# A change to a kernel

A Trainium2 kernel in raw Bass. Each change is traced through the code before it is run; then its result is given, and at the end why.

## The inputs

From the reference program:

~~~python
kernel_name = 'mk_pixart_seq_d1_seqx_r4_5fe24f'
~~~

The reference program's inputs, by name, type and shape:

~~~text
x: float32 [16, 256, 256]
cond_1024: float32 [16, 256]
ctx_1024: float32 [16, 256, 256]
L0_xcond_W_mod: float32 [256, 1536]
L0_xcond_b_mod: float32 [1536]
L0_xcond_W_qkv: float32 [256, 768]
L0_xcond_b_qkv: float32 [768]
L0_xcond_W_proj: float32 [256, 256]
L0_xcond_b_proj: float32 [256]
L0_xcond_W_qc: float32 [256, 256]
L0_xcond_b_qc: float32 [256]
L0_xcond_W_kvc: float32 [256, 512]
L0_xcond_b_kvc: float32 [512]
L0_xcond_W_cproj: float32 [256, 256]
L0_xcond_b_cproj: float32 [256]
L0_xcond_W_mlp1: float32 [256, 1024]
L0_xcond_b_mlp1: float32 [1024]
L0_xcond_W_mlp2: float32 [1024, 256]
L0_xcond_b_mlp2: float32 [256]
~~~

## The kernel

This version passes the check below. Parts that the changes do not touch are left out, as marked.

~~~python
import concourse.bass as bass
from concourse import mybir
from contextlib import ExitStack
fp32 = mybir.dt.float32
f32r = mybir.dt.float32r
ALU = mybir.AluOpType
ACT = mybir.ActivationFunctionType
AXIS = mybir.AxisListType
B, N, H, NH, MLP = 16, 256, 256, 16, 1024
HD = H // NH
CB = H // 128
NB = N // 128
FB = MLP // 128
PAIRS = NH // 2
EPS = 1e-6
SCALE = HD ** -0.5
HI, LO = 0, 1
PLAN = {
    "A": [("scan_x", 0, 0, 0), ("attend_y", -2, 0, 0),
          ("split_y1", -2, 0, 0),
          ("stats_c", -1, 0, 0),
          ("up0", -3, 0, 1), ("up1", -3, 0, 1),
          ("pv_x3", -1, 1, 1),
          ("max_y1", -2, 2, 2),
          ("norm_x1", -1, 2, 2),
          ("apply_c", -1, 3, 3),
          ("out_x", -1, 4, 4),
          ("stats_y", -1, 5, 5),
          ("T_c", -1, 5, 6),
          ("pv_y0", -2, 5, 6), ("up2", -3, 6, 7), ("up3", -3, 6, 7), ("apply_y", -1, 7, 7),
          ("split_x0", 0, 8, 8),
          ("k_y", -1, 8, 9), ("T_y", -1, 8, 9),
          ("pv_y1", -2, 9, 9), ("max_x0", 0, 9, 10),
          ("q_y", -1, 10, 11), ("v_x", 0, 12, 12),
          ("norm_y0", -2, 12, 13), ("pv_y2", -2, 13, 13)],
    "B": [("scan_y", -1, 0, 0), ("attend_x", 0, 0, 0),
          ("split_x1", 0, 0, 0),
          ("stats_x", 1, 0, 0),
          ("down0", -3, 0, 1),
          ("pv_y3", -2, 1, 1),
          ("max_x1", 0, 2, 2),
          ("norm_y1", -2, 2, 2), ("apply_x", 1, 3, 3),
          ("out_y", -2, 4, 4),
          ("stats_m", -2, 5, 5), ("pv_x0", 0, 5, 5),
          ("T_x", 1, 6, 6), ("apply_m", -2, 7, 7),
          ("k_x", 1, 8, 8), ("split_y0", -1, 8, 8),
          ("q_x", 1, 9, 9), ("T_m", -2, 9, 10),
          ("pv_x1", 0, 9, 9), ("max_y0", -1, 10, 11),
          ("v_y", -1, 11, 12),
          ("norm_x0", 0, 12, 13), ("pv_x2", 0, 13, 13), ("down1", -3, 14, 15)],
}
STAGES = [(name, shift) for section in "AB" for name, shift, _, _ in PLAN[section]]
RANK = {name: i for i, (name, _) in enumerate(STAGES)}
SHIFT = dict(STAGES)
FIRST, LAST = -1, B + 2
LOOP = (4, B - 1)
UPS = [f"up{u}" for u in range(FB // 2)]
ACT_USES = {n: 1 for n in ("T_y", "T_c", "q_y", "k_y", "T_x", "T_m", "q_x", "k_x", *UPS)}
BANK_USES = ACT_USES | {n: 1 for n in ("out_x", "max_x0", "max_x1", "v_x", "out_y", "max_y0", "max_y1", "v_y",
                                       "down0", "down1")}
SCANS = {"scan_x": NH, "scan_y": NH}
ATTENDS = {"attend_x": NH, "attend_y": NH}
GROUPS = {f"pv_{s}{g}": 1 for s in "xy" for g in range(4)}
HALVES = {f"norm_{s}{h}": 1 for s in "xy" for h in range(2)}
NORMS = {"stats_c": 1, "stats_y": 1, "stats_m": 1, "stats_x": 1}
LOADS = {"x": {"q_x": 12}, "y": {"q_y": 12}}
MAXIMA = {"split_x0": 1, "split_x1": 1, "split_y0": 1, "split_y1": 1}
ROWS = [{"max_x0": 2, "max_y0": 2}, {"max_x1": 2, "max_y1": 2}]
LINKS = {n: 1 for n in ("stats_c", "stats_y", "stats_x", "stats_m", "T_x", "T_m", *MAXIMA)}
def build(nc, x, cond, ctx_in, W_mod, b_mod, W_qkv, b_qkv, W_proj, b_proj, W_qc, b_qc, W_kvc, b_kvc,
          W_cproj, b_cproj, W_mlp1, b_mlp1, W_mlp2, b_mlp2, out):
    def before(per, t, stage):
        def at(step, clamp):
            total = 0
            for name, n in per.items():
                ran = step + SHIFT[name] + (1 if RANK[name] < RANK[stage] else 0)
                total += n * (min(max(ran, 0), B) if clamp else ran)
            return total
        if isinstance(t, int):
            return at(t, True)
        slope = at(1, False) - at(0, False)
        base = at(0, False)
        return t * slope + base if slope else base
    def bank_of(t, stage, use):
        return (before(BANK_USES, t if isinstance(t, int) else LOOP[0], stage) + use) % 2
    def wait(eng, sem, value):
        if not isinstance(value, int) or value > 0:
            eng.wait_ge(sem, value)
    def head_of(half, g, j):
        return (2 * (2 * half + g) + j // 2) + PAIRS * (j % 2)
    es = ExitStack()
    with es:
        def sb(name, shape, dt=fp32):
            return es.enter_context(nc.sbuf_tensor(name, shape, dt))
        def sem(name):
            return es.enter_context(nc.semaphore(name))
        def dram(name, shape, dt=fp32):
            return nc.dram_tensor(name, shape, dt, kind="Internal").ap()
        WT = sb("WT", [128, 2, 4 * 2048], f32r)
        def weight(start, blocks, cols):
            return [WT[:, part, start:start + blocks * cols].rearrange("p (c n) -> p c n", c=blocks)
                    for part in (HI, LO)]
        w_qkv = weight(0, CB, 3 * H)
        w_qc = weight(1536, CB, H)
        w_kvc = weight(2048, CB, 2 * H)
        w_proj = weight(3072, 2, H)
        w_cproj = weight(3584, 2, H)
        w_mlp1 = weight(4096, CB, MLP)
        w_mlp2 = weight(6144, FB, H)
        QS = {s: sb(f"QS_{s}", [128, PAIRS, N], f32r) for s in "xy"}
        KS = {s: sb(f"KS_{s}", [128, PAIRS, N], f32r) for s in "xy"}
        V = {s: sb(f"V_{s}", [128, NB, NH, 32]) for s in "xy"}
        P = sb("P", [128, 8, NB, N])
        SQ = sb("SQ", [128, 2, 2, N], f32r)
        SK = sb("SK", [128, 2, 2, N], f32r)
        xT_x = sb("xT_x", [128, 2, CB, N], f32r)
        xT_y = sb("xT_y", [128, 2, CB, N], f32r)
        xT_c = sb("xT_c", [128, 2, CB, N], f32r)
        xT_m = sb("xT_m", [128, 2, CB, N], f32r)
        HH = sb("HH", [128, 2, FB, N], f32r)
        HF = sb("HF", [128, 2, 2, N])
# ... lines 122 to 133 left out
        PT = sb("PT", [128, 2, 8, 32])
        PN = sb("PN", [128, 8, 2, HD])
        PO = sb("PO", [128, N])
        OT = sb("OT", [128, 2, 2, N], f32r)
        rsum = sb("rsum", [128, 2, 8])
        MX = sb("MX", [128, NB, 2, 2, PAIRS // 2])
        MH = sb("MH", [128, 2, NB, 2, 2, PAIRS // 2], f32r)
        MT = [sb(f"MT{i}", [NH, N], f32r) for i in range(2)]
# ... lines 142 to 169 left out
        scan_bank = [es.enter_context(nc.psum_tensor(f"scan{i}", [128, 512], fp32)) for i in range(2)]
        score_bank = [es.enter_context(nc.psum_tensor(f"score{i}", [128, 512], fp32)) for i in range(2)]
        pv_bank = [es.enter_context(nc.psum_tensor(f"pv{i}", [128, 512], fp32)) for i in range(2)]
        bank = [es.enter_context(nc.psum_tensor(f"bank{i}", [128, 512], fp32)) for i in range(2)]
# ... lines 174 to 201 left out
        s_exp = sem("s_exp")
        s_pv = sem("s_pv")
        s_pv_read = sem("s_pv_read")
        s_OT = sem("s_OT")
# ... lines 206 to 226 left out
            def turned(lo, hi):
                return (dst[:, lo:hi].rearrange("p (b d h) -> p b h d", d=HD, h=PAIRS // 2),
                        src[:, lo:hi].rearrange("p (b h d) -> p b h d", d=HD, h=PAIRS // 2))
            def plain(lo, hi):
                return dst[:, lo:hi], src[:, lo:hi]
# ... lines 232 to 238 left out
        def steps(eng, step):
            for t in range(FIRST, LOOP[0]):
                yield_step(step, t)
            with eng.Fori(LOOP[0], LOOP[1]) as t:
                step(t, lambda name: True)
            for t in range(LOOP[1], LAST + 1):
                yield_step(step, t)
        def yield_step(step, t):
            step(t, lambda name: 0 <= t + SHIFT[name] < B)
        def section(letter, t, has, slot, tasks, column=2):
            for s in range(NH):
                slot(s)
                for stage in PLAN[letter]:
                    name = stage[0]
                    if stage[column] == s and name in tasks and has(name):
                        tasks[name](t)
        MODC, QKVC, QCC, KVCC, MLPC = 0, 12, 18, 20, 24
        PARTS = ((HI, HI), (HI, LO), (LO, HI))
        @block.sync
        def _(sp):
# ... lines 259 to 270 left out
                sp.dma_start(dst[:, :], src.partition_broadcast(128)).then_inc(s_const, 16)
            def load_weights(i):
                if i < 2:
                    sp.wait_ge(s_mod, 2)
                else:
                    sp.wait_ge(s_weight_lo, i - 1)
                to = stage_w[:, (i % 2) * 2048:(i % 2 + 1) * 2048]
                if i == 0:
                    sp.dma_start(to[:, 0:1536].rearrange("p (c n) -> p c n", c=CB),
                                 W_qkv.rearrange("(c p) n -> p c n", p=128)).then_inc(s_weight[i], 16)
                    sp.dma_start(to[:, 1536:2048].rearrange("p (c n) -> p c n", c=CB),
                                 W_qc.rearrange("(c p) n -> p c n", p=128)).then_inc(s_weight[i], 16)
                elif i == 1:
                    sp.dma_start(to[:, 0:1024].rearrange("p (c n) -> p c n", c=CB),
                                 W_kvc.rearrange("(c p) n -> p c n", p=128)).then_inc(s_weight[i], 16)
                    for k, w in enumerate((W_proj, W_cproj)):
                        dst = to[:, 1024 + 512 * k:1536 + 512 * k].rearrange("p (c n) -> p c n", c=2)
                        for g in range(2):
                            for j in range(4):
                                row = 32 * j + HD * g
                                for half in range(2):
                                    head = head_of(half, g, j)
                                    sp.dma_start(dst[row:row + HD, half, :],
                                                 w[head * HD:(head + 1) * HD, :]).then_inc(s_weight[i], 16)
                elif i == 2:
                    sp.dma_start(to.rearrange("p (c n) -> p c n", c=CB),
                                 W_mlp1.rearrange("(c p) n -> p c n", p=128)).then_inc(s_weight[i], 16)
                else:
                    sp.dma_start(to.rearrange("p (c n) -> p c n", c=FB),
                                 W_mlp2.rearrange("(c p) n -> p c n", p=128)).then_inc(s_weight[i], 16)
            sp.wait_ge(s_modC, 1)
            sp.dma_start(d_mod.rearrange("b p k -> p b k"), mod_all[:, :, :]).then_inc(s_modD, 16)
            load_weights(0)
            sp.wait_ge(s_modC, 2)
            sp.dma_start(d_gate, gate_all).then_inc(s_modD, 16)
            sp.wait_ge(s_modD, 32)
            def stack(t, s, which, half):
                src, dst, parts = {"q": (SQ, QS[s], (HI, HI, LO)), "k": (SK, KS[s], (HI, LO, HI))}[which]
                if half == 0:
                    sp.wait_ge(s_bank_done, before(BANK_USES, t, f"{which}_{s}") + 1)
                for par in range(2):
                    for c, part in enumerate(parts):
                        row = 64 * par + HD * c
                        sp.dma_start(dst[row:row + HD, 4 * half:4 * half + 4, :].bitcast(fp32),
                                     src[64 * half:64 * half + 64, part, par, :].bitcast(fp32))\
                            .then_inc(s_load[s][half], 16)
            def second_halves(t, s, attend, has):
                wait(sp, s_score_full, before(ATTENDS, t, attend) + (NH if has(attend) else 0))
                stack(t, s, "k", 1)
                stack(t, s, "q", 1)
            def rows(t, s, half):
                sp.wait_ge(s_bank_done, before(BANK_USES, t, f"max_{s}{half}") + 1)
                for par in range(2):
                    row = 64 * par + 3 * HD
                    sp.dma_start(QS[s][row:row + 2, 4 * half:4 * half + 4, :].bitcast(fp32),
                                 MT[half][8 * par:8 * par + 8, :].bitcast(fp32)).then_inc(s_row[half], 16)
            def step(t, has):
                if has("down0"):
                    wait(sp, s_y, (t - 3) * 2)
                    sp.dma_start(gate_m[:, :], d_gate[t - 3, H:2 * H].partition_broadcast(128)).then_inc(s_gate_m, 16)
                if has("max_y1"):
                    rows(t, "y", 1)
                if has("T_m"):
                    sp.dma_start(mod_m[:, :], d_mod[t - 2, :, 4:8]).then_inc(s_modm, 16)
                if has("scan_x"):
                    wait(sp, s_x1, t)
                    sp.dma_start(gate_a[:, :], d_gate[t, 0:H].partition_broadcast(128)).then_inc(s_gate_a, 16)
                if has("scan_x"):
                    wait(sp, s_xn_c, t)
                    sp.dma_start(c_in[:, :, :], ctx_in[t].rearrange("(a p) c -> p a c", p=128)).then_inc(s_c, 16)
                if has("k_y"):
                    stack(t, "y", "k", 0)
                if has("max_x0"):
                    rows(t, "x", 0)
                if has("q_y"):
                    stack(t, "y", "q", 0)
                if has("stats_x"):
                    wait(sp, s_x_bias, t + 1)
                    sp.dma_start(x_in[:, :, :], x[t + 1].rearrange("(a p) c -> p a c", p=128)).then_inc(s_x, 16)
                    sp.dma_start(mod_x[:, :], d_mod[t + 1, :, 0:4]).then_inc(s_modx, 16)
                if isinstance(t, int) and t == FIRST:
                    load_weights(1)
                    load_weights(2)
                if has("q_y"):
                    second_halves(t, "y", "attend_y", has)
                if isinstance(t, int) and t == 0:
                    load_weights(3)
                if has("max_x1"):
                    rows(t, "x", 1)
                if has("k_x"):
                    stack(t, "x", "k", 0)
                    stack(t, "x", "q", 0)
                if has("max_y0"):
                    rows(t, "y", 0)
                if has("q_x"):
                    second_halves(t, "x", "attend_x", has)
                if has("down1"):
                    sp.wait_ge(s_y, (t - 3) * 2 + 2)
                    sp.dma_start(out[t - 3].rearrange("(a p) c -> p a c", p=128), y[:, :, :]).then_inc(s_out, 16)
            steps(sp, step)
            sp.wait_ge(s_out, 16 * B)
        @block.gpsimd
        def _(pool):
            nc.gpsimd.memset(ident[:, :], 0.0).then_inc(s_pool, 1)
            pool.wait_ge(s_pool, 1)
            nc.gpsimd.affine_select(out=ident[:, :], in_=ident[:, :], compare_op=ALU.not_equal, fill=1.0, base=0,
                                    pattern=[[-1, 128]], channel_multiplier=1).then_inc(s_ident, 1)
            nc.gpsimd.memset(V["x"][:, :, :, :], 1.0)
            nc.gpsimd.memset(V["y"][:, :, :, :], 1.0).then_inc(s_ident, 1)
            nc.gpsimd.memset(KS["x"][:, :, :].bitcast(fp32), 1.0)
            nc.gpsimd.memset(KS["y"][:, :, :].bitcast(fp32), 1.0).then_inc(s_ident, 1)
            nc.gpsimd.memset(eps[:, :], EPS)
            nc.gpsimd.memset(minus_half[:, :], -0.5).then_inc(s_ident, 1)
            pool.wait_ge(s_ident, 4)
            pool.wait_ge(s_const, 16 * 5)
            def deviation(t, stage, n):
                pool.wait_ge(s_mv, before(NORMS, t, stage) + 1)
                nc.gpsimd.tensor_tensor(var_eps[:, 0:n], mv[:, 0:n, 1], eps[:, 0:n], ALU.add).then_inc(s_eps, 1)
                pool.wait_ge(s_eps, before(NORMS, t, stage) + 1)
                nc.gpsimd.tensor_tensor(rstd[:, 0:n], var_eps[:, 0:n], minus_half[:, 0:n], ALU.pow).then_inc(s_rstd, 1)
            def hidden_low(t, u):
                pool.wait_ge(s_bank_done, before(BANK_USES, t, f"up{u}") + 1)
                nc.gpsimd.tensor_tensor(HH[:, LO, 2 * u:2 * u + 2, :], HF[:, u % 2, :, :],
                                        HH[:, HI, 2 * u:2 * u + 2, :].bitcast(fp32),
                                        ALU.subtract).then_inc(s_hidden_lo, 1)
            def step(t, has):
                if has("stats_c"):
                    deviation(t, "stats_c", 2)
                if has("up0"):
                    hidden_low(t, 0)
                    hidden_low(t, 1)
                if has("stats_y"):
                    deviation(t, "stats_y", 2)
                if has("up0"):
                    hidden_low(t, 2)
                    hidden_low(t, 3)
                if has("scan_x"):
                    pool.wait_ge(s_gate_a, t * 16 + 16)
                    nc.gpsimd.tensor_tensor(gb_a[:, :], gate_a[:, :], bc_proj[:, :], ALU.mult).then_inc(s_gb_a, 1)
                    pool.wait_ge(s_x, t * 16 + 16)
                    pool.wait_ge(s_gb_a, t + 1)
                    for a in range(NB):
                        last = nc.gpsimd.tensor_tensor(x_bias[:, a, :], x_in[:, a, :], gb_a[:, :], ALU.add)
                    last.then_inc(s_x_bias, 1)
                if has("up0"):
                    pool.wait_ge(s_gate_m, (t - 3) * 16 + 16)
                    nc.gpsimd.tensor_tensor(gb_m[:, :], gate_m[:, :], bc_mlp2[:, :], ALU.mult).then_inc(s_gb_m, 1)
                    pool.wait_ge(s_gb_m, t - 2)
                    for a in range(NB):
                        last = nc.gpsimd.tensor_tensor(x2_bias[:, a, :], x2[:, a, :], gb_m[:, :], ALU.add)
                    last.then_inc(s_x2_bias, 1)
                if has("stats_x"):
                    deviation(t, "stats_x", 2)
                if has("stats_m"):
                    deviation(t, "stats_m", 2)
                if has("stats_y"):
                    for a in range(NB):
                        last = nc.gpsimd.tensor_tensor(x1_bias[:, a, :], x1[:, a, :], bc_cproj[:, :], ALU.add)
                    last.then_inc(s_x1_bias, 1)
            steps(pool, step)
        @block.tensor
        def _(pe):
            pe.wait_ge(s_ident, 3)
            pe.wait_ge(s_small, 16 * 8)
            pe.wait_ge(s_bias_rows, 1)
            nc.tensor.transpose(scan_bank[0][:, 0:32], bias_rows, ident[0:32, 0:32])
            nc.tensor.transpose(scan_bank[0][:, 32:64], turned_rows, ident[0:32, 0:32])
            pe.wait_ge(s_silu, 1)
            for c in range(CB):
                last = nc.tensor.transpose(scan_bank[1][:, c * B:(c + 1) * B],
                                           cond_sb[:, 2, c * 128:(c + 1) * 128], ident[0:B, 0:B])
            last.then_inc(s_startT, 1)
            pe.wait_ge(s_startC, 1)
            pe.wait_ge(s_wmod, 16)
            wmod = P[:, :, :, :].rearrange("p a b c -> p (a b c)")[:, 0:CB * 6 * H].rearrange("p (c n) -> p c n", c=CB)
            for k, blk in enumerate((0, 1, 2, 3, 6, 7, 8, 9)):
                for c in range(CB):
                    last = nc.tensor.matmul(score_bank[0][:, k * B:(k + 1) * B], wmod[:, c, blk * 128:(blk + 1) * 128],
                                            silu_T[:, c, :], start=(c == 0), stop=(c == CB - 1))
            last.then_inc(s_mod, 1)
            for i in range(2):
                for c in range(CB):
                    last = nc.tensor.matmul(score_bank[1][0:B, i * H:(i + 1) * H], silu_T[:, c, :],
                                            wmod[:, c, (3 * i + 2) * H:(3 * i + 3) * H],
                                            start=(c == 0), stop=(c == CB - 1))
            last.then_inc(s_mod, 1)
            pe.wait_ge(s_modC, 2)
            def take(t, stage, use):
                wait(pe, s_bank_done, before(BANK_USES, t, stage) + use - 1)
                return bank[bank_of(t, stage, use)]
            def transposes(t, stage, use, src):
                to = take(t, stage, use)
                for c in range(CB):
                    for a in range(NB):
                        last = nc.tensor.transpose(to[:, c * N + a * 128:c * N + (a + 1) * 128],
                                                   src[:, a, c * 128:(c + 1) * 128], ident[:, :])
                last.then_inc(s_bank_full, 1)
            def columns(t, stage, use, w, xT, blocks):
                to = take(t, stage, use)
                for i, blk in enumerate(blocks):
                    n = 0
                    for c in range(CB):
                        for a, b in PARTS:
                            last = nc.tensor.matmul(to[:, i * N:(i + 1) * N], w[a][:, c, blk * 128:(blk + 1) * 128],
                                                    xT[:, b, c, :], start=(n == 0), stop=(n == 3 * CB - 1))
                            n += 1
                last.then_inc(s_bank_full, 1)
            def tokens(to, xT, w, c0, blocks, at, a):
                n = 0
                for c in range(blocks):
                    for i, j in PARTS:
                        last = nc.tensor.matmul(to[:, at:at + H], xT[:, i, c, a * 128:(a + 1) * 128],
                                                w[j][:, c, c0:c0 + H], start=(n == 0), stop=(n == 3 * blocks - 1))
                        n += 1
                return last
            def values(t, stage, w, c0, xT):
                to = take(t, stage, 0)
                for a in range(NB):
                    last = tokens(to, xT, w, c0, CB, a * H, a)
                last.then_inc(s_bank_full, 1)
            def maxima(t, stage, half):
                to = take(t, stage, 0)
                pe.wait_ge(s_max, before(MAXIMA, t, stage))
                for a in range(NB):
                    last = nc.tensor.transpose(to[0:NH, a * 128:(a + 1) * 128],
                                               MH[:, half, a, :, :, :].rearrange("p a b c -> p (a b c)").bitcast(fp32),
                                               ident[:, :])
                last.then_inc(s_bank_full, 1)
            def outputs(t, stage, w, attend):
                to = take(t, stage, 0)
                pe.wait_ge(s_OT, before(HALVES, t, f"norm_{attend}1") + 1)
                for a in range(NB):
                    last = tokens(to, OT, w, 0, 2, a * H, a)
                last.then_inc(s_bank_full, 1)
            def up(t, u):
                if u == 0:
                    pe.wait_ge(s_bank_done, before(BANK_USES, t - 1, "T_m") + 1)
                columns(t, f"up{u}", 0, w_mlp1, xT_m, (2 * u, 2 * u + 1))
            def down(t, a):
                if a == 0:
                    pe.wait_ge(s_hidden_lo, (t - 3) * 4 + 4)
                to = take(t, f"down{a}", 0)
                tokens(to, HH, w_mlp2, 0, FB, 0, a).then_inc(s_bank_full, 1)
            def transposed(t, stage, ready, count, src):
                pe.wait_ge(ready, count)
                transposes(t, stage, 0, src)
            def split_of(t, stage):
                pe.wait_ge(s_bank_done, before(BANK_USES, t, stage) + 1)
            def product(t, stage, after, w, xT, blocks):
                split_of(t, after)
                columns(t, stage, 0, w, xT, blocks)
            def weighted(t, s, grp):
                half, g = divmod(grp, 2)
                section_start = {"x3": "scan_x", "y3": "scan_y", "x": "scan_y", "y": "scan_x"}
                start = section_start[f"{s}3" if grp == 3 else s]
                pe.wait_ge(s_exp, before(ATTENDS, t, start) + (0 if grp == 3 else 4 * grp + 4))
                if g == 0:
                    later = t + 1 if (s, half) == ("x", 1) else t
                    wait(pe, s_pv_read, before(HALVES, later, f"norm_{s}{half}") - 1)
                for kb in range(NB):
                    for j in range(4):
                        last = nc.tensor.matmul(
                            pv_bank[half][32 * j:32 * j + 32, g * N:(g + 1) * N],
                            V[s][:, kb, head_of(half, g, j), :],
                            P[:, (4 * grp + j) % 8, kb, :], start=(kb == 0), stop=(kb == NB - 1))
                last.then_inc(s_pv, 1)
            tasks = {
                **{f"up{u}": lambda t, u=u: up(t, u) for u in range(FB // 2)},
                **{f"pv_{s}{g}": lambda t, s=s, g=g: weighted(t, s, g) for s in "xy" for g in range(4)},
                "v_x": lambda t: values(t, "v_x", w_qkv, 2 * H, xT_x),
                "v_y": lambda t: values(t, "v_y", w_kvc, H, xT_c),
                "out_x": lambda t: outputs(t, "out_x", w_proj, "x"),
                "T_y": lambda t: transposed(t, "T_y", s_xn_y, t, xn_a),
                "T_c": lambda t: transposed(t, "T_c", s_xn_c, t, xn_b),
                "q_y": lambda t: product(t, "q_y", "T_y", w_qc, xT_y, (0, 1)),
                "k_y": lambda t: product(t, "k_y", "T_c", w_kvc, xT_c, (0, 1)),
                "max_x0": lambda t: maxima(t, "max_x0", 0),
                "max_x1": lambda t: maxima(t, "max_x1", 1),
                "down0": lambda t: down(t, 0),
                "T_x": lambda t: transposed(t, "T_x", s_xn_x, t + 2, xn_b),
                "down1": lambda t: down(t, 1),
                "out_y": lambda t: outputs(t, "out_y", w_cproj, "y"),
                "T_m": lambda t: transposed(t, "T_m", s_xn_m, t - 1, xn_a),
                "q_x": lambda t: product(t, "q_x", "T_x", w_qkv, xT_x, (0, 1)),
                "k_x": lambda t: product(t, "k_x", "T_x", w_qkv, xT_x, (2, 3)),
                "max_y0": lambda t: maxima(t, "max_y0", 0),
                "max_y1": lambda t: maxima(t, "max_y1", 1),
            }
            def heads(letter, t, has, s1, s2):
                scan, attend = "scan_" + s1, "attend_" + s2
                scans = before(SCANS, t, scan)
                scores = before(ATTENDS, t, attend)
                def slot(s):
                    p, par = divmod(s, 2)
                    if has(scan):
                        if s % PAIRS == 0:
                            pe.wait_ge(s_load[s1][s // PAIRS], before(LOADS[s1], t, scan) * 16)
                        wait(pe, s_scan_done, scans + s - 1)
                        for a in range(NB):
                            last = nc.tensor.matmul(
# ... lines 571 to 573 left out
                        last.then_inc(s_scan_full, 1)
                    if has(attend):
                        if s % PAIRS == 0:
                            half = s // PAIRS
                            brought = before(ROWS[half], t, f"max_{s2}{half}") + 2 if half else \
                                before(ROWS[half], t, attend)
                            pe.wait_ge(s_row[half], brought * 16)
                        wait(pe, s_exp, scores + s - 1)
                        for kb in range(NB):
                            last = nc.tensor.matmul(
                                score_bank[s % 2][:, kb * N:(kb + 1) * N],
                                KS[s2][64 * par:64 * par + 3 * HD + 2, p, kb * 128:(kb + 1) * 128],
                                QS[s2][64 * par:64 * par + 3 * HD + 2, p, :], start=True, stop=True)
                        last.then_inc(s_score_full, 1)
                section(letter, t, has, slot, tasks)
            def step(t, has):
                if isinstance(t, int) and t == 1:
                    pe.wait_ge(s_weight_lo, 4)
                heads("A", t, has, "x", "y")
                if isinstance(t, int) and t == FIRST:
                    pe.wait_ge(s_weight_lo, 1)
                heads("B", t, has, "y", "x")
            steps(pe, step)
        @block.scalar
        def _(act):
            act.wait_ge(s_small, 16 * 8)
            nc.scalar.activation(cond_sb[:, 1, :], cond_sb[:, 0, :], ACT.Exp, scale=-1.0).then_inc(s_exp0, 1)
            def split_weights(i):
                act.wait_ge(s_weight[i], 16 * (2, 33, 1, 1)[i])
                for dst, src in weight_views(i, HI):
                    last = nc.scalar.activation(dst, src, ACT.Copy)
                last.then_inc(s_weight_hi, 1)
            split_weights(0)
            def full(t, stage, use=0):
                act.wait_ge(s_bank_full, before(BANK_USES, t, stage) + use + 1)
                return bank[bank_of(t, stage, use)]
            def copied(t, stage, dst):
                src = full(t, stage)
                nc.scalar.activation(dst[:, HI, :, :].rearrange("p c n -> p (c n)"), src[:, :],
                                     ACT.Copy).then_inc(s_bank_hi, 1)
            def modulated(t, stage, mod, loaded, count):
                act.wait_ge(loaded, count)
                src = full(t, stage)
                for c in range(CB):
                    last = nc.scalar.activation(xm[:, c, :], src[:, c * N:(c + 1) * N], ACT.Identity,
                                                bias=mod[:, c:c + 1], scale=mod[:, 2 + c:3 + c])
                last.then_inc(s_bank_hi, 1)
            def projected(t, stage, dst, col):
                if stage[0] == "k":
                    for s in "xy":
                        for half in range(2):
                            wait(act, s_load[s][half], before(LOADS[s], t, stage) * 16)
                src = full(t, stage)
                for i in range(2):
                    last = nc.scalar.activation(dst[:, HI, i, :], src[:, i * N:(i + 1) * N], ACT.Identity,
                                                bias=bias_cols[:, col + i:col + i + 1])
                last.then_inc(s_bank_hi, 1)
            def up(t, u):
                src = full(t, f"up{u}")
                wait(act, s_hidden_lo, (t - 3) * 4 + u - 1)
                for i in range(2):
                    col = MLPC + 2 * u + i
                    last = nc.scalar.activation(HF[:, u % 2, i, :], src[:, i * N:(i + 1) * N],
                                                ACT.Gelu_apprx_tanh, bias=bias_cols[:, col:col + 1])
                last.then_inc(s_bank_hi, 1)
            tasks = {
                **{f"up{u}": lambda t, u=u: up(t, u) for u in range(FB // 2)},
                "T_y": lambda t: copied(t, "T_y", xT_y),
                "T_c": lambda t: copied(t, "T_c", xT_c),
                "q_y": lambda t: projected(t, "q_y", SQ, 32 + QCC),
                "k_y": lambda t: projected(t, "k_y", SK, 32 + KVCC),
                "T_x": lambda t: modulated(t, "T_x", mod_x, s_modx, (t + 1) * 16 + 16),
                "T_m": lambda t: modulated(t, "T_m", mod_m, s_modm, (t - 2) * 16 + 16),
                "q_x": lambda t: projected(t, "q_x", SQ, 32 + QKVC),
                "k_x": lambda t: projected(t, "k_x", SK, 32 + QKVC + 2),
            }
            def heads(letter, t, has, attend):
                scores = before(ATTENDS, t, attend)
                def slot(s):
                    if has(attend):
                        act.wait_ge(s_score_full, scores + s + 1)
                        if s % 4 == 0:
                            wait(act, s_pv, before(GROUPS, t, attend) + s // 4)
                        nc.scalar.activation(P[:, s % 8, :, :].rearrange("p a n -> p (a n)"), score_bank[s % 2][:, :],
                                             ACT.Exp, scale=SCALE).then_inc(s_exp, 1)
                section(letter, t, has, slot, tasks)
            def step(t, has):
                if isinstance(t, int) and t == 0:
                    split_weights(1)
                heads("A", t, has, "attend_y")
                if isinstance(t, int) and t == 0:
                    split_weights(2)
                    split_weights(3)
                    act.wait_ge(s_weight_lo, 4)
                heads("B", t, has, "attend_x")
            steps(act, step)
        @block.vector
        def _(dve):
            nc.vector.memset(QS["x"][:, :, :].bitcast(fp32), 0.0)
            nc.vector.memset(QS["y"][:, :, :].bitcast(fp32), 0.0)
            dve.wait_ge(s_small, 16 * 8)
            nc.vector.tensor_copy(turned_rows.rearrange("p (b d h) -> p b h d", d=HD, h=PAIRS // 2),
                                  bias_rows.rearrange("p (b h d) -> p b h d", d=HD, h=PAIRS // 2))\
                .then_inc(s_bias_rows, 1)
            dve.wait_ge(s_exp0, 1)
            nc.vector.tensor_scalar_add(cond_sb[:, 2, :], cond_sb[:, 1, :], 1.0).then_inc(s_silu_part, 1)
            dve.wait_ge(s_silu_part, 1)
            nc.vector.reciprocal(cond_sb[:, 1, :], cond_sb[:, 2, :]).then_inc(s_silu_part, 1)
            dve.wait_ge(s_silu_part, 2)
            nc.vector.tensor_tensor(cond_sb[:, 2, :], cond_sb[:, 1, :], cond_sb[:, 0, :], ALU.mult).then_inc(s_silu, 1)
            dve.wait_ge(s_startT, 1)
            nc.vector.tensor_copy(bias_cols[:, :], scan_bank[0][:, 0:64])
            nc.vector.tensor_copy(silu_T[:, :, :].rearrange("p c b -> p (c b)"),
                                  scan_bank[1][:, 0:CB * B]).then_inc(s_startC, 1)
            dve.wait_ge(s_startC, 1)
            dve.wait_ge(s_mod, 1)
            for k, blk in enumerate((0, 1, 2, 3, 6, 7, 8, 9)):
                last = nc.vector.tensor_scalar(mod_all[:, :, k], score_bank[0][:, k * B:(k + 1) * B],
                                               bias_cols[:, blk:blk + 1], float(k % 4 // 2), ALU.add, ALU.add)
            last.then_inc(s_modC, 1)
            dve.wait_ge(s_mod, 2)
            dve.wait_ge(s_small, 16 * 8)
            nc.vector.tensor_tensor(gate_all, score_bank[1][0:B, :], gate_bias, ALU.add).then_inc(s_modC, 1)
            def split_weights(i):
                dve.wait_ge(s_weight_hi, i + 1)
                for (dst, src), (high, _) in zip(weight_views(i, LO), weight_views(i, HI)):
                    last = nc.vector.tensor_tensor(dst, src, high.bitcast(fp32), ALU.subtract)
                last.then_inc(s_weight_lo, 1)
            split_weights(0)
            dve.wait_ge(s_const, 16 * 5)
            dve.wait_ge(s_ident, 3)
            def link(t, stage, instruction):
                instruction.then_inc(s_link, 1)
                dve.wait_ge(s_link, before(LINKS, t, stage) + 1)
            def full(t, stage, use=0):
                dve.wait_ge(s_bank_full, before(BANK_USES, t, stage) + use + 1)
                return bank[bank_of(t, stage, use)]
            def hi_done(t, stage, use=0):
                dve.wait_ge(s_bank_hi, before(ACT_USES, t, stage) + use + 1)
            def stats_of(t, stage, inputs):
                k = 0
                for src in inputs:
                    for a in range(NB):
                        last = nc.vector.bn_stats(stats[:, k, :], src[:, a, :])
                        k += 1
                link(t, stage, last)
                nc.vector.memset(spare[:, :], 0.0)
                for i in range(k):
                    last = nc.vector.bn_aggr(mv[:, i, :], stats[:, i, :])
                last.then_inc(s_mv, 1)
            def apply(t, stage, pairs):
                dve.wait_ge(s_mv, before(NORMS, t, stage))
                dve.wait_ge(s_rstd, before(NORMS, t, stage))
                k = 0
                for src, dst, ready in pairs:
                    for a in range(NB):
                        last = nc.vector.tensor_scalar(dst[:, a, :], src[:, a, :], mv[:, k, 0:1], rstd[:, k:k + 1],
                                                       ALU.subtract, ALU.mult)
                        k += 1
                    last.then_inc(ready, 1)
            def split_modulated(t, stage, xT):
                hi_done(t, stage)
                link(t, stage, nc.vector.tensor_copy(xT[:, HI, :, :], xm[:, :, :]))
                nc.vector.tensor_tensor(xT[:, LO, :, :], xm[:, :, :], xT[:, HI, :, :].bitcast(fp32),
                                        ALU.subtract).then_inc(s_bank_done, 1)
            def split_copied(t, stage, xT):
                src = full(t, stage)
                hi_done(t, stage)
                nc.vector.tensor_tensor(xT[:, LO, :, :].rearrange("p c n -> p (c n)"), src[:, :],
                                        xT[:, HI, :, :].rearrange("p c n -> p (c n)").bitcast(fp32),
                                        ALU.subtract).then_inc(s_bank_done, 1)
            def projected(t, stage, dst, col):
                src = full(t, stage)
                hi_done(t, stage)
                for i in range(2):
                    last = nc.vector.scalar_tensor_tensor(
                        out=dst[:, LO, i, :], in0=src[:, i * N:(i + 1) * N], scalar=bias_cols[:, col + i:col + i + 1],
                        in1=dst[:, HI, i, :].bitcast(fp32), op0=ALU.add, op1=ALU.subtract)
                last.then_inc(s_bank_done, 1)
            def values(t, s):
                src = full(t, "v_" + s)
                for a in range(NB):
                    last = nc.vector.tensor_tensor(
                        V[s][:, a, :, 0:HD], src[:, a * H:(a + 1) * H].rearrange("p (h d) -> p h d", d=HD),
                        bc_v[s][:, :].rearrange("p (h d) -> p h d", d=HD), ALU.add)
                last.then_inc(s_bank_done, 1)
            def normalise(t, s, half):
                done = before(HALVES, t, f"norm_{s}{half}")
                def link_pv(n, instruction):
                    instruction.then_inc(s_link_pv, 1)
                    dve.wait_ge(s_link_pv, done * 4 + n)
                dve.wait_ge(s_pv, before(GROUPS, t, f"pv_{s}{2 * half + 1}") + 1)
                nc.vector.transpose(PT[:, :, :, :].rearrange("p a b c -> p (a b c)"), pv_bank[half][:, :])\
                    .then_inc(s_pv_read, 1)
# ... lines 768 to 775 left out
            def split_maxima(t, s, half):
                step = t - 1 if (s, half) == ("y", 1) else t
                dve.wait_ge(s_scan_done, before(SCANS, step, "scan_" + s) + PAIRS * (half + 1))
                src = MX[:, :, half, :, :]
                link(t, f"split_{s}{half}", nc.vector.tensor_copy(MH[:, half, :, :, HI, :], src))
                nc.vector.tensor_tensor(MH[:, half, :, :, LO, :], src, MH[:, half, :, :, HI, :].bitcast(fp32),
                                        ALU.subtract).then_inc(s_max, 1)
            def copy_maxima(t, s, half):
                stage = f"max_{s}{half}"
                src = full(t, stage)
                wait(dve, s_row[half], before(ROWS[half], t, stage) * 16)
                nc.vector.tensor_copy(MT[half][:, :], src[0:NH, 0:N]).then_inc(s_bank_done, 1)
            def out_x(t):
                src = full(t, "out_x")
                for a in range(NB):
                    last = nc.vector.tensor_tensor(gated[:, a, :], src[:, a * H:(a + 1) * H], gate_a[:, :], ALU.mult)
                last.then_inc(s_bank_done, 1)
                dve.wait_ge(s_bank_done, before(BANK_USES, t, "out_x") + 1)
                dve.wait_ge(s_x_bias, t)
                wait(dve, s_x1_bias, t - 1)
                nc.vector.tensor_tensor(x1[:, :, :], gated[:, :, :], x_bias[:, :, :], ALU.add).then_inc(s_x1, 1)
            def out_y(t):
                src = full(t, "out_y")
                dve.wait_ge(s_x1_bias, t - 1)
                wait(dve, s_x2_bias, t - 2)
                nc.vector.tensor_tensor(x2[:, :, :].rearrange("p a c -> p (a c)"), src[:, :],
                                        x1_bias[:, :, :].rearrange("p a c -> p (a c)"),
                                        ALU.add).then_inc(s_bank_done, 1)
            def up(t, u):
                hi_done(t, f"up{u}")
                nc.vector.tensor_copy(HH[:, HI, 2 * u:2 * u + 2, :], HF[:, u % 2, :, :]).then_inc(s_bank_done, 1)
            def down(t, a):
                if a == 0:
                    dve.wait_ge(s_x2_bias, t - 2)
                    wait(dve, s_out, (t - 3) * 16)
                src = full(t, f"down{a}")
                nc.vector.tensor_tensor(y[:, a, :], src[:, 0:H], gate_m[:, :], ALU.mult).then_inc(s_bank_done, 1)
                dve.wait_ge(s_bank_done, before(BANK_USES, t, f"down{a}") + 1)
                nc.vector.tensor_tensor(y[:, a, :], y[:, a, :], x2_bias[:, a, :], ALU.add).then_inc(s_y, 1)
            def stats_c(t):
                dve.wait_ge(s_c, t * 16)
                stats_of(t, "stats_c", (c_in,))
            def stats_y(t):
                dve.wait_ge(s_x1, t)
                stats_of(t, "stats_y", (x1,))
            def stats_x(t):
                dve.wait_ge(s_x, (t + 1) * 16 + 16)
                stats_of(t, "stats_x", (x_in,))
            def stats_m(t):
                dve.wait_ge(s_bank_done, before(BANK_USES, t, "out_y") + 1)
                stats_of(t, "stats_m", (x2,))
            tasks = {
                **{f"up{u}": lambda t, u=u: up(t, u) for u in range(FB // 2)},
                **{f"norm_{s}{half}": lambda t, s=s, half=half: normalise(t, s, half)
                   for s in "xy" for half in range(2)},
                "out_x": out_x,
                "stats_y": stats_y,
                "stats_c": stats_c,
                "apply_c": lambda t: apply(t, "apply_c", ((c_in, xn_b, s_xn_c),)),
                "apply_y": lambda t: apply(t, "apply_y", ((x1, xn_a, s_xn_y),)),
                "T_y": lambda t: split_copied(t, "T_y", xT_y),
                "T_c": lambda t: split_copied(t, "T_c", xT_c),
                "q_y": lambda t: projected(t, "q_y", SQ, 32 + QCC),
                "k_y": lambda t: projected(t, "k_y", SK, 32 + KVCC),
                "split_x0": lambda t: split_maxima(t, "x", 0),
                "max_x0": lambda t: copy_maxima(t, "x", 0),
                "v_y": lambda t: values(t, "y"),
                "split_x1": lambda t: split_maxima(t, "x", 1),
# ... lines 844 to 846 left out
                "down0": lambda t: down(t, 0),
                "T_x": lambda t: split_modulated(t, "T_x", xT_x),
                "down1": lambda t: down(t, 1),
                "out_y": out_y,
                "stats_m": stats_m,
                "apply_m": lambda t: apply(t, "apply_m", ((x2, xn_a, s_xn_m),)),
                "T_m": lambda t: split_modulated(t, "T_m", xT_m),
                "q_x": lambda t: projected(t, "q_x", SQ, 32 + QKVC),
                "k_x": lambda t: projected(t, "k_x", SK, 32 + QKVC + 2),
                "split_y0": lambda t: split_maxima(t, "y", 0),
                "max_y0": lambda t: copy_maxima(t, "y", 0),
                "v_x": lambda t: values(t, "x"),
                "split_y1": lambda t: split_maxima(t, "y", 1),
                "max_y1": lambda t: copy_maxima(t, "y", 1),
            }
            def heads(letter, t, has, scan):
                def slot(s):
                    if has(scan):
                        p, par = divmod(s, 2)
                        half, p = divmod(p, PAIRS // 2)
                        dve.wait_ge(s_scan_full, before(SCANS, t, scan) + s + 1)
                        nc.vector.tensor_reduce(MX[:, :, half, par, p], scan_bank[s % 2][:, :].rearrange("p (a n) -> p a n", a=NB),
                                                AXIS.X, ALU.max, negate=True).then_inc(s_scan_done, 1)
                section(letter, t, has, slot, tasks, column=3)
            def step(t, has):
                if isinstance(t, int) and t == 0:
                    split_weights(1)
                heads("A", t, has, "scan_x")
                if isinstance(t, int) and t == 0:
                    split_weights(2)
                    split_weights(3)
                heads("B", t, has, "scan_y")
            steps(dve, step)
_INS = ["x", "cond_1024", "ctx_1024"] + ["L0_xcond_" + n for n in (
    "W_mod", "b_mod", "W_qkv", "b_qkv", "W_proj", "b_proj", "W_qc", "b_qc", "W_kvc", "b_kvc",
    "W_cproj", "b_cproj", "W_mlp1", "b_mlp1", "W_mlp2", "b_mlp2")]
def kernel(**inputs):
# ... lines 884 to 888 left out
    for name in _INS:
        a = np.ascontiguousarray(inputs[name])
        arrays["in_" + name] = a
        args.append(nc.dram_tensor("in_" + name, a.shape, mybir.dt.from_np(a.dtype), kind="ExternalInput").ap())
    args.append(nc.dram_tensor("out_x", (B, N, H), fp32, kind="ExternalOutput").ap())
# ... lines 894 to 897 left out
~~~

## The check

Each version is built for the chip and then run in the instruction-level simulator with its race detector on. The run must end, and the outputs must be finite and agree with the reference within bounds. A version can fail by a data race, a semaphore race, a deadlock, NaN or inf, wrong values, a read of memory that it has not written, or a refusal by the build. The simulator fills memory that was never written with NaN and refuses most reads of bytes that still belong to an earlier tile.

## Change 1, to the kernel above

~~~diff
--- before.py
+++ after.py
@@ -25,14 +25,14 @@
           ("norm_x1", -1, 2, 2),
           ("apply_c", -1, 3, 3),
           ("out_x", -1, 4, 4),
-          ("stats_y", -1, 5, 5),
-          ("T_c", -1, 5, 6),
-          ("pv_y0", -2, 5, 6), ("up2", -3, 6, 7), ("up3", -3, 6, 7), ("apply_y", -1, 7, 7),
+          ("stats_y", -1, 4, 4),
+          ("T_c", -1, 5, 5),
+          ("pv_y0", -2, 5, 6), ("apply_y", -1, 6, 6), ("T_y", -1, 7, 8),
           ("split_x0", 0, 8, 8),
-          ("k_y", -1, 8, 9), ("T_y", -1, 8, 9),
-          ("pv_y1", -2, 9, 9), ("max_x0", 0, 9, 10),
-          ("q_y", -1, 10, 11), ("v_x", 0, 12, 12),
-          ("norm_y0", -2, 12, 13), ("pv_y2", -2, 13, 13)],
+          ("k_y", -1, 8, 9), ("q_y", -1, 9, 10), ("pv_y1", -2, 9, 10),
+          ("max_x0", 0, 10, 11),
+          ("up2", -3, 11, 12), ("up3", -3, 11, 12),
+          ("norm_y0", -2, 13, 13), ("pv_y2", -2, 13, 13), ("v_x", 0, 14, 15)],
     "B": [("scan_y", -1, 0, 0), ("attend_x", 0, 0, 0),
           ("split_x1", 0, 0, 0),
           ("stats_x", 1, 0, 0),
@@ -40,10 +40,10 @@
           ("pv_y3", -2, 1, 1),
           ("max_x1", 0, 2, 2),
           ("norm_y1", -2, 2, 2), ("apply_x", 1, 3, 3),
-          ("out_y", -2, 4, 4),
-          ("stats_m", -2, 5, 5), ("pv_x0", 0, 5, 5),
-          ("T_x", 1, 6, 6), ("apply_m", -2, 7, 7),
-          ("k_x", 1, 8, 8), ("split_y0", -1, 8, 8),
+          ("T_x", 1, 4, 5),
+          ("out_y", -2, 5, 6),
+          ("stats_m", -2, 6, 6), ("pv_x0", 0, 6, 6),
+          ("k_x", 1, 8, 8), ("apply_m", -2, 8, 8), ("split_y0", -1, 8, 8),
           ("q_x", 1, 9, 9), ("T_m", -2, 9, 10),
           ("pv_x1", 0, 9, 9), ("max_y0", -1, 10, 11),
           ("v_y", -1, 11, 12),
@@ -340,10 +340,10 @@
                     sp.dma_start(c_in[:, :, :], ctx_in[t].rearrange("(a p) c -> p a c", p=128)).then_inc(s_c, 16)
                 if has("k_y"):
                     stack(t, "y", "k", 0)
+                if has("q_y"):
+                    stack(t, "y", "q", 0)
                 if has("max_x0"):
                     rows(t, "x", 0)
-                if has("q_y"):
-                    stack(t, "y", "q", 0)
                 if has("stats_x"):
                     wait(sp, s_x_bias, t + 1)
                     sp.dma_start(x_in[:, :, :], x[t + 1].rearrange("(a p) c -> p a c", p=128)).then_inc(s_x, 16)
@@ -401,9 +401,6 @@
                     hidden_low(t, 1)
                 if has("stats_y"):
                     deviation(t, "stats_y", 2)
-                if has("up0"):
-                    hidden_low(t, 2)
-                    hidden_low(t, 3)
                 if has("scan_x"):
                     pool.wait_ge(s_gate_a, t * 16 + 16)
                     nc.gpsimd.tensor_tensor(gb_a[:, :], gate_a[:, :], bc_proj[:, :], ALU.mult).then_inc(s_gb_a, 1)
@@ -412,6 +409,9 @@
                     for a in range(NB):
                         last = nc.gpsimd.tensor_tensor(x_bias[:, a, :], x_in[:, a, :], gb_a[:, :], ALU.add)
                     last.then_inc(s_x_bias, 1)
+                if has("up0"):
+                    hidden_low(t, 2)
+                    hidden_low(t, 3)
                 if has("up0"):
                     pool.wait_ge(s_gate_m, (t - 3) * 16 + 16)
                     nc.gpsimd.tensor_tensor(gb_m[:, :], gate_m[:, :], bc_mlp2[:, :], ALU.mult).then_inc(s_gb_m, 1)
@@ -653,7 +653,9 @@
                     if has(attend):
                         act.wait_ge(s_score_full, scores + s + 1)
                         if s % 4 == 0:
-                            wait(act, s_pv, before(GROUPS, t, attend) + s // 4)
+                            group = f"pv_{attend[-1]}{s // 4 - 2}"
+                            wait(act, s_pv, before(GROUPS, t, attend) if s == 0 else
+                                 before(GROUPS, t, f"pv_{attend[-1]}0") if s == 4 else before(GROUPS, t, group) + 1)
                         nc.scalar.activation(P[:, s % 8, :, :].rearrange("p a n -> p (a n)"), score_bank[s % 2][:, :],
                                              ACT.Exp, scale=SCALE).then_inc(s_exp, 1)
                 section(letter, t, has, slot, tasks)
~~~

### Trace

1. Hunks in order.
- PLAN A: stats_y to slot 4, T_c to (5,5), apply_y to 6, T_y to (7,8) and ahead of k_y, q_y to (9,10), max_x0 to (10,11), up2/up3 to (11,12), v_x last at (14,15). This touches RANK, the two `bank` PSUM tensors, s_bank_full, s_bank_hi, s_bank_done, xn_a, V["x"].
- PLAN B: T_x to (4,5) before out_y (5,6); stats_m 6, pv_x0 6, apply_m 8. This touches xm, xT_x, mv, s_link, s_pv.
- Sync: the y/q half-0 stack is issued before `rows(t,"x",0)` (QS_y, QS_x, s_load, s_row).
- Pool: hidden_low 2 and 3 come after x_bias (HF, HH, s_hidden_lo).
- Scalar: the s_pv targets before exp writes P.

2. Counters are derived from RANK, so each engine's order must follow it. Bank uses in A by rank: up0, up1, max_y1, out_x, T_c, T_y, k_y, q_y, max_x0, up2, up3, v_x. PE slots are 0,0,2,4,5,7,8,9,10,11,11,14; DVE slots are 1,1,2,4,5,8,9,10,11,12,12,15. Both are monotone. B: down0, max_x1, T_x, out_y, k_x, q_x, T_m, max_y0, v_y, down1, with PE 0,2,4,5,8,9,9,10,11,14 and DVE 1,2,5,6,8,9,10,11,12,15. The sum is 12+10=22, even, so `bank_of` computed at t=4 holds in every loop trip.

3. ACT runs column 2: up0, up1, T_c, T_y, k_y, q_y, up2, up3, then T_x, k_x, q_x, T_m. That is the ACT_USES order. LINKS on DVE: split_y1, stats_c, stats_y, split_x0, split_x1, stats_x, T_x, stats_m, split_y0, T_m; slots 0,0,4,8 and 0,0,5,6,8,10 agree. NORMS order stats_c, stats_y, stats_x, stats_m equals Pool's order.

4. Can the bank ring stall? `take` waits for all uses but the last. T_y at PE 7 needs out_x done, and its source needs apply_y at DVE 6; scans 0..6 are already issued. k_y at 8 needs T_c (DVE 5). q_y at 9 needs T_y (DVE 8, after scan 8). max_x0 at 10 needs k_y (DVE 9). up2 at 11 needs q_y (DVE 10); up3 at 11 needs max_x0 (DVE 11), whose reduce needs scan 11, issued at the start of PE slot 11. v_x at 14 needs up2. In B, T_x at 4 needs s_xn_x from DVE 3; out_y needs max_x1; q_x needs out_y (DVE 6); T_m needs k_x and apply_m (both DVE 8); v_y needs T_m (DVE 10). No cycle appears.

5. Is Pool able to feed these? T_y needs rstd for stats_y; before it Pool needs nothing from this step later than up1 (DVE 1). T_x needs rstd for stats_x; before it come `hidden_low(t, 3)` (up3, DVE 12 of A), gate_m and x2_bias. The gate_m DMA waits `(t - 3) * 2` on s_y, met by the previous step. ACT up2 and up3 wait for hidden_low 0 and 1, still early in Pool. `down0` needs all four lows in B, reachable.

6. With hidden_low 2/3 moved, does x_bias lose a guard against out_x reading item t-1? Pool waits `s_gate_a, t * 16 + 16`; that DMA waits `s_x1, t`, reached only when this step's out_x has finished. Closed. x2_bias still follows hidden_low 3, hence last step's down1 reads. x1_bias is written after the s_mv wait of stats_m, which follows out_y.

7. The norm buffers: stats_y at DVE 4 overwrites mv after apply_c at 3, and apply_c had waited s_rstd, so Pool had read the old mv. Pool rewrites rstd only after stats_y's s_mv, which follows apply_c. stats_y directly follows out_x on DVE. The Trainium skill's VectorE page says the DRAIN does not make a same-engine read after write safe; `dve.wait_ge(s_x1, t)` supplies that wait. stats_m after out_y waits s_bank_done.

8. P reuse. At s==0 the target is the count before attend, which includes the other stream's group 2. At s==4, `before(GROUPS, t, "pv_y0")` includes pv_x3, the last reader of P[4:8]; for x it includes pv_y3. At s==8 and 12, pv_*0 and pv_*1 plus one are exact.
First trip t=0, attend_x: pv_y3 does not exist. s==4 targets 0, s==8 targets 1, s==12 targets 2. The old +1 at s==4 would have asked for pv_x0, now at PE 6, while score 6 needs exp of head 4; the new expression removes that cycle. At t=17 attend_y, pv_x3 of item 16 is absent and clamps out. Middle trips give the old numbers.

9. Is V["x"] complete before pv_x0 when v_x is so late? `weighted` prints only s_exp and s_pv_read waits. PE `take` for max_x1 at B 2 covers v_x when down0 lies between (t≥3, including 15). At t=0,1,2 down0 is absent, so max_x1 covers only the use before v_x; then T_x at B 4 covers v_x, before pv_x0 at 6. T_x is missing only from t=15, where down0 exists. Overwriting V["x"] at DVE 15 follows s_bank_full of v_x, after pv_x3 on PE; the Trainium skill's TensorE page says MATMULs complete in program order.
For V["y"], T_c or up0 still covers v_y before pv_y0 (t=2: out_x covers it; t=17: up0).

10. Shared tensors. xn_a: apply_m at B 8 follows DVE's T_y wait on bank_full; apply_y follows T_m likewise. xn_b: apply_x follows T_c, apply_c follows T_x. xT_x: T_x's DVE writes need bank_full of T_x, after v_x's reads. xm: T_m on PE takes after T_x is done, so ACT cannot overwrite early. xT_m: up2/up3 in A precede T_m's write in B. OT: out_y at PE 5 is observed by DVE 6 before norm_x0 at 13; lines inside normalise are left out, but its slots on DVE are unchanged.

11. Sync order. k_y, q_y, max_x0 finish in that order, so the stacks and rows wait monotonically. The q stack overwrites QS_y pairs 0..3, heads 0..7; q_y's matmul follows score 9 on PE, so those reads are over. SQ is reused under the k_y/k_x s_load waits, and q still follows k on ACT. scan_y slot 0 needs the half-0 loads, which need nothing from B. rows x0 guards MT[0] through `wait(dve, s_row[half], ...)`, and attend_x waits s_row.

12. PSUM conflicts: DVE reads T_x, T_y, k and q banks after `hi_done`, and PE retakes a bank only after s_bank_done. Pool reads HF, HH only after bank_done of that up; ACT's HF wait is unchanged. No allocation or operand shape changes.

13. Nothing found fails. The riskiest new access is pv_x0 reading V["x"] after the late v_x in steps 0 to 2, closed by `wait(pe, s_bank_done, before(BANK_USES, t, stage) + use - 1)` at T_x. Next is head 4's write of P, closed by the new pv_*0 count. The forecast is a pass, with residual risk in the unprinted parts of normalise.

Verdict before the run: it passes the check (chance of passing: 91 in 100).

### Result

The version passed the check.

## Why change 1 passed

A near version deadlocked:

~~~text
DeadlockException: Deadlock detected!
simulate(): machine quiescent with 48 timeline(s) still parked — deadlock:
  core 0 I-1082: parked on SemWait { wait: SyncWait { sync_type: semaphore, id: 131, ant_name: Some("s_exp"), wait_mode: sem_ge_imm, wait_value: Some(5), wait_reg: None }, receive_overhead_ns: 29 }
  core 0 I-152: parked on SemWait { wait: SyncWait { sync_type: semaphore, id: 127, ant_name: Some("s_bank_done"), wait_mode: sem_ge_imm, wait_value: Some(8), wait_reg: None }, receive_overhead_ns: 0 }
[cut]
~~~

From that version to this one:

~~~diff
--- before.py
+++ after.py
@@ -654,5 +654,7 @@
                         act.wait_ge(s_score_full, scores + s + 1)
                         if s % 4 == 0:
-                            wait(act, s_pv, before(GROUPS, t, attend) + s // 4)
+                            group = f"pv_{attend[-1]}{s // 4 - 2}"
+                            wait(act, s_pv, before(GROUPS, t, attend) if s == 0 else
+                                 before(GROUPS, t, f"pv_{attend[-1]}0") if s == 4 else before(GROUPS, t, group) + 1)
                         nc.scalar.activation(P[:, s % 8, :, :].rearrange("p a n -> p (a n)"), score_bank[s % 2][:, :],
                                              ACT.Exp, scale=SCALE).then_inc(s_exp, 1)
~~~

The easiest place to break is the exp that first writes `P[:, 4:8]` in `attend_x` of the opening steps. The change moves `pv_x0` from PE slot 5 to slot 6. At t=0 `before(GROUPS, t, attend)` is 0, since no group has run yet, and `pv_y3`, which would otherwise give the next increment, has no item. The near version's `+ s // 4` therefore asked for `s_pv` ≥ 1 at head 4, an increment that only `pv_x0` could give. PE reaches `pv_x0` only after slot 6's scores, which first wait `wait(pe, s_exp, scores + s - 1)` = 0 + 6 - 1 = 5, the exp of head 4. That is a cycle. The message shows `s_exp` with `wait_value: Some(5)`, likely this PE wait. The park on `s_bank_done` 8 is likely the sync engine's `k_x` stack, since `k_x` is the eighth bank use and PE issues it at slot 8.

The new `before(GROUPS, t, f"pv_{attend[-1]}0") if s == 4` gives 0 here. In middle trips it counts the other stream's group 3, the last reader of those slots. Heads 8 and 12 wait for this item's groups 0 and 1. The kernel before the change kept the old formula safely because `pv_x0` stood at slot 5, needing only `s_exp` ≥ 4, the exps of heads 0 to 3. The rule comes from the code: a wait must not need work queued behind its own result.

On a chip. No chip run of this version is shown, and a pass in the simulator leaves that open.

The trace in hindsight. The forecast was right, and step 8 decided it: it derived the targets 0, 1, 2 and the very cycle that the near version ran into. Step 12 is false where it says "DVE reads T_x, T_y, k and q banks after `hi_done`": `split_modulated` reads `xm`, so only ACT reads the T_x bank. Step 10 is false in "apply_y follows T_m likewise": for T_m the DVE has no `bank_full` wait, only `hi_done` on `s_bank_hi`, which ACT raises after its own `bank_full` wait. Both orders still hold. The pass settles, for the simulator, the late `v_x` and the doubt over the unprinted part of `normalise`, on which step 10's OT remark rested.

To carry over. When a PV group moves to a later slot in a software-pipelined schedule, recompute at the first trips every buffer-reuse wait written as a base plus a constant. Where the other stream's group does not exist yet, the constant may demand a group that is queued behind the waiting work.
